# A change to a kernel

A Trainium2 kernel in raw Bass. Each change is traced through the code before it is run; then its result is given, and at the end why.

## The inputs

From the reference program:

~~~python
kernel_name = 'mk_seq_preln_d1_jaxref_r2_fae7c4'
~~~

The reference program's inputs, by name, type and shape:

~~~text
L0_attn_x: float32 [8, 2048, 512]
L0_attn_in_proj_w: float32 [512, 1536]
L0_attn_in_proj_b: float32 [1536]
L0_attn_short_w: float32 [512, 1, 3]
L0_attn_short_b: float32 [512]
L0_attn_fw1: float32 [1, 64]
L0_attn_fb1: float32 [64]
L0_attn_fw2: float32 [64, 128]
L0_attn_fb2: float32 [128]
L0_attn_fw3: float32 [128, 1024]
L0_attn_fb3: float32 [1024]
L0_attn_out_w: float32 [512, 512]
L0_attn_out_b: float32 [512]
L0_ffn_W: float32 [32, 512, 512]
L0_ffn_b: float32 [32, 512]
L0_ffn_ids: int32 [8]
L0_ffn_weights: float32 [8]
~~~

## The kernel

This version passes the check below. Parts that the changes do not touch are left out, as marked.

~~~python
from contextlib import ExitStack
import numpy as np
import concourse.bass as bass
from concourse import mybir
F32 = mybir.dt.float32
F32R = mybir.dt.float32r
I32 = mybir.dt.int32
ALU = mybir.AluOpType
ACT = mybir.ActivationFunctionType
P = 128
B = 8
L = 2048
C = 512
CT = C // P
N1H = P
N2 = L // N1H
N = 2 * L
SLOTS = P
ROWS = 2 * SLOTS
KG = 4
GROUPS = SLOTS // KG
GB = B + 1
# ... lines 23 to 26 left out
def stage_matrices():
    n1 = np.arange(N1H)[:, None, None]
    n2 = np.arange(N2)[None, :, None]
    k1 = np.arange(SLOTS)[None, None, :]
    n = n1 * N2 + n2
    ang = 2 * np.pi * ((n * k1) % N) / N
    sign = np.where(n1[:, :, 0] % 2 == 0, 1.0, -1.0)
    s1 = np.zeros((N1H, N2, SLOTS, 2))
    s1[..., 0] = np.cos(ang)
    s1[..., 1] = -np.sin(ang)
    s1[:, :, 0, 0] = 1.0
    s1[:, :, 0, 1] = sign
    s1x = np.zeros((1, SLOTS, 2))
    ax = 2 * np.pi * (((N - 1) * np.arange(SLOTS)) % N) / N
    s1x[0, :, 0] = np.cos(ax)
    s1x[0, :, 1] = -np.sin(ax)
    s1x[0, 0] = [1.0, -1.0]
    s4 = np.zeros((SLOTS, 2, N2, N1H))
    a4 = ang.transpose(2, 1, 0)
    s4[:, 0] = 2 * np.cos(a4) / N
    s4[:, 1] = -2 * np.sin(a4) / N
    s4[0, 0] = 1.0 / N
    s4[0, 1] = sign.T / N
    m = np.arange(N2)
    a = 2 * np.pi * ((m[:, None] * m[None, :]) % N2) / N2
    c, s = np.cos(a), np.sin(a)
    fwd = np.zeros((2, N2, 2, N2))
    fwd[0, :, 0], fwd[1, :, 0] = c, s
    fwd[0, :, 1], fwd[1, :, 1] = -s, c
    inv = np.zeros((2, N2, 2, N2))
    inv[0, :, 0], inv[1, :, 0] = c, -s
    inv[0, :, 1], inv[1, :, 1] = s, c
    half = N2 // 2
    fsp = np.zeros((2, N2, 2, N2))
    isp = np.zeros((2, N2, 2, N2))
    fsp[0, :, 0, 0] = 1.0
    fsp[0, :, 1, 0] = (-1.0) ** m
    isp[0, 0, 0, :] = 1.0
    isp[1, 0, 0, :] = (-1.0) ** m
    for k in range(1, half):
        fsp[0, :, 0, k], fsp[0, :, 1, k] = c[:, k], -s[:, k]
        isp[0, k, 0, :], isp[1, k, 0, :] = 2 * c[:, k], -2 * s[:, k]
    for k in range(half):
        b = 2 * np.pi * m * (k + 0.5) / N2
        fsp[1, :, 0, half + k], fsp[1, :, 1, half + k] = np.cos(b), -np.sin(b)
        isp[0, half + k, 1, :], isp[1, half + k, 1, :] = 2 * np.cos(b), -2 * np.sin(b)
    def same(f):
        out = np.zeros_like(f)
        out[:, :, 0] = out[:, :, 1] = f[:, :, 0]
# ... lines 76 to 105 stand in the diff
        for stage, lag in stages:
            t = s - lag
            if t >= tiles and not last:
                stage(i + 1, t - tiles)
            elif 0 <= t < tiles:
                stage(i, t)
    for s in range(fill):
        step(0, s, False)
    def one_pass(i, last):
        for s in range(fill, tiles + fill):
            step(i, s, last)
    one_pass(0, False)
    with eng.Fori(1, outer - 1) as i:
        one_pass(i, False)
    one_pass(outer - 1, True)
def old(b, t, n):
    return not (isinstance(b, int) and b * N2 + t < n)
def hyena_adapter_kernel(nc, x, in_w, in_b, short_w, short_b, fw1, fb1, fw2, fb2, fw3, fb3,
                         out_w, out_b, w_ad, b_ad, ids, weights, consts, out):
    ctx = ExitStack()
    spec1 = nc.dram_tensor("spec1", [GB, ROWS * N2, C], F32, kind="Internal").ap()
    spec3 = nc.dram_tensor("spec3", [B, ROWS * N2, C], F32, kind="Internal").ap()
    gate_t = nc.dram_tensor("gate_t", [B, N2, P, C], F32, kind="Internal").ap()
    first_v = nc.dram_tensor("first_v", [B, C], F32, kind="Internal").ap()
    edge_f = nc.dram_tensor("edge_f", [2, P, N2 * C], F32, kind="Internal").ap()
    ad_wt = nc.dram_tensor("ad_wt", [P, CT * C], F32, kind="Internal").ap()
    ad_bias = nc.dram_tensor("ad_bias", [P, C], F32, kind="Internal").ap()
    def sem(name):
        return ctx.enter_context(nc.semaphore(name))
    def mm3(pe, out_ps, w_hi, w_lo, d_hi, d_lo, first, last):
        pe.matmul(out_ps, w_hi, d_hi, start=first, stop=False)
        pe.matmul(out_ps, w_hi, d_lo, start=False, stop=False)
        return pe.matmul(out_ps, w_lo, d_hi, start=False, stop=last)
    def prep():
        with ExitStack() as st:
            def sb(name, shape, dt=F32):
                return st.enter_context(nc.sbuf_tensor(name, shape, dt))
            def ps(name):
                return st.enter_context(nc.psum_tensor(name, [P, C], F32))
# ... lines 145 to 165 left out
            s1 = sb("ps1", [P, N2, ROWS])
            s1x = sb("ps1x", [1, ROWS])
# ... lines 168 to 181 left out
            pA = [ps("pA0"), ps("pA1")]
            pB = [ps("pB0"), ps("pB1")]
# ... lines 184 to 207 left out
            block = st.enter_context(nc.Block())
            LOADS = 15 * 16
            @block.sync
            def _(sp):
# ... lines 212 to 225 left out
                sp.dma_start(s1[:], consts["s1"]).then_inc(loaded, 16)
                sp.dma_start(s1x[:], consts["s1x"]).then_inc(loaded, 16)
# ... lines 228 to 235 left out
                for n2 in range(N2):
                    sp.wait_ge(s1_out, 2 * n2 + 2)
                    for j in range(2):
                        sp.dma_start(spec1[B].rearrange("(j p n) c -> n p j c", j=2, n=N2)[n2][:, j, :],
# ... lines 240 to 246 left out
            @block.gpsimd
            def _(pool):
                pool.memset(ones[:], 1.0).then_inc(zeroed, 1)
                pool.memset(inside[:], 1.0).then_inc(zeroed, 1)
                pool.wait_ge(zeroed, 2)
                pool.memset(inside[:, 0:1], 0.0).then_inc(zeroed, 1)
                pool.memset(inside[:, LP - 1:LP], 0.0).then_inc(zeroed, 1)
                pool.memset(h2[:, 0:1], 0.0).then_inc(zeroed, 1)
                pool.memset(h2[:, LP - 1:LP], 0.0).then_inc(zeroed, 1)
                pool.memset(ht[:, L:L + 1], 0.0).then_inc(zeroed, 1)
                for ct in range(CT):
                    pool.wait_ge(edge_done, 2 * ct + 2)
                    for q, buf in ((0, edge), (1, edge2)):
                        pool.dma_start(edge_f[q].rearrange("p (n c r) -> c p n r", n=N2, c=CT)[ct], buf[:]).then_inc(edge_stored, 16)
                    pool.wait_ge(edge_stored, 32 * (ct + 1))
            @block.scalar
            def _(act):
                act.wait_ge(loaded, LOADS)
                act.activation(h1[:], pos[:], ACT.Gelu, bias=b1c[:], scale=w1c[:]).then_inc(h1_done, 1)
                for q in range(L // C):
                    act.wait_ge(h2_ps, q + 1)
                    act.activation(h2[:, 1 + q * C:1 + (q + 1) * C], pA[q % 2][:], ACT.Gelu, bias=b2c[:]).then_inc(h2_done, 1)
                for e in range(N2 + 2):
                    act.wait_ge(H_ps, e + 1)
                    act.activation(H[:, e, :], pA[e % 2][:], ACT.Copy).then_inc(H_done, 1)
                for ct in range(CT):
                    if ct >= 1:
                        act.wait_ge(edge_done, 2 * ct)
                    for q in range(L // C):
                        act.wait_ge(ht_ps, ct * (L // C) + q + 1)
                        act.activation(ht[:, q * C:(q + 1) * C], pA[q % 2][:], ACT.Identity,
                                       bias=b3c[:, ct:ct + 1]).then_inc(ht_done, 1)
                for n2 in range(N2):
                    for j in range(2):
                        act.wait_ge(s1_ps, 2 * n2 + j + 1)
                        if n2 >= 1:
                            act.wait_ge(s1_stored, 32 * n2)
                        act.activation(s1o[:, j, :], pB[j][:], ACT.Copy).then_inc(s1_out, 1)
            @block.tensor
            def _(pe):
# ... lines 287 to 295 left out
                for e in range(N2 + 2):
                    if e >= 2:
                        pe.wait_ge(H_done, e - 1)
                    cols = slice(e, e + (N1H - 1) * N2 + 1, N2)
# ... lines 300 to 310 left out
                for n2 in range(N2):
                    edge_row = n2 == N2 - 1
                    for j in range(2):
                        if n2 >= 1:
                            pe.wait_ge(s1_out, 2 * n2 + j - 1)
                        mm = pe.matmul(pB[j][:], s1[:, n2, j * P:(j + 1) * P], g[:, n2, :], start=True, stop=not edge_row)
                        if edge_row:
                            mm = pe.matmul(pB[j][:], s1x[:, j * P:(j + 1) * P], g_before[:], start=False, stop=True)
# ... lines 319 to 328 left out
            @block.vector
            def _(dve):
# ... lines 331 to 336 left out
                dve.tensor_tensor(g_before[:], H[0:1, 1, :], tap[0:1, 2, :], ALU.mult).then_inc(g_done, 1)
                for n2 in range(N2):
                    dve.tensor_tensor(g[:, n2, :], H[:, n2, :], tap[:, 0, :], ALU.mult).then_inc(tap_step, 1)
                    for w in (1, 2):
                        dve.tensor_tensor(gx[:, w - 1, :], H[:, n2 + w, :], tap[:, w, :], ALU.mult).then_inc(tap_step, 1)
                    steps += 3
                    for w in (1, 2):
                        dve.wait_ge(tap_step, steps)
                        last = dve.tensor_tensor(g[:, n2, :], g[:, n2, :], gx[:, w - 1, :], ALU.add)
# ... lines 346 to 349 left out
                for ct in range(CT):
# ... lines 351 to 354 left out
                    dve.tensor_tensor_scan(cum[:], ones[:], ht[:, 0:L], 0.0, ALU.mult, ALU.add).then_inc(cum_done, 1)
                    dve.tensor_scalar(edge[:], ht[:, 1:L + 1].rearrange("p (r n) -> p n r", n=N2), tapc[:, ct, 2:3], -1.0,
                                      ALU.mult, ALU.mult).then_inc(edge_done, 1)
                    dve.wait_ge(cum_done, ct + 1)
                    dve.tensor_scalar(edge2[:], cum[:].rearrange("p (r n) -> p n r", n=N2), sbc[:, ct:ct + 1], None,
                                      ALU.mult).then_inc(edge_done, 1)
                for k in range(NIDS):
                    dve.wait_ge(w_in, 32 * (k + 1))
                    if k == 0:
                        dve.tensor_scalar(wsum[:], wload[:], wgt[:, 0:1], None, ALU.mult).then_inc(w_used, 1)
                        dve.tensor_scalar(bsum[:], bload[:], wgt[:, 0:1], None, ALU.mult).then_inc(w_used, 1)
                        continue
                    dve.wait_ge(w_used, 2 * k)
                    dve.scalar_tensor_tensor(wsum[:], wload[:], wgt[:, k:k + 1], wsum[:], ALU.mult, ALU.add).then_inc(w_used, 1)
                    dve.scalar_tensor_tensor(bsum[:], bload[:], wgt[:, k:k + 1], bsum[:], ALU.mult, ALU.add).then_inc(w_used, 1)
# ... lines 370 to 372 left out
    def front():
        with ExitStack() as st:
            def sb(name, shape, dt=F32):
                return st.enter_context(nc.sbuf_tensor(name, shape, dt))
            def ps(name):
                return st.enter_context(nc.psum_tensor(name, [P, C], F32))
            s1h = sb("s1h", [P, N2, ROWS], F32R)
            s1l = sb("s1l", [P, N2, ROWS], F32R)
# ... lines 381 to 405 left out
            psT = [ps("psT0"), ps("psT1")]
            psV = [ps("psV0"), ps("psV1")]
            psS = [ps("psS0"), ps("psS1")]
            psX = [ps("psX0"), ps("psX1")]
# ... lines 410 to 416 left out
            x_in = [sem(f"f_x_in{i}") for i in range(2)]
# ... lines 418 to 438 left out
            block = st.enter_context(nc.Block())
# ... lines 440 to 444 left out
            @block.sync
            def _(sp):
# ... lines 447 to 454 left out
                sp.dma_start(raw[:, 0:N2 * ROWS], consts["s1"].rearrange("p n r -> p (n r)")).then_inc(w_in, 16)
                def load_x(b, t):
# ... lines 457 to 460 left out
                    sp.dma_start(xg[:, slot], x[b].rearrange("(p n) c -> p n c", n=N2)[:, t:t + SUB, :]).then_inc(x_in[slot], 16)
                def store(b, t):
# ... lines 463 to 472 left out
                                     s1o[:, slot, j]).then_inc(s_stored[slot], 16)
                def store_x2(b, t):
                    if t % SUB != SUB - 1:
                        return
                    slot = (t // SUB) % 2
                    sp.wait_ge(x2_out, tile_no(b, t) + 1)
# ... lines 479 to 485 stand in the diff
                sp.wait_ge(v0_out, 16 * B)
            @block.scalar
            def _(act):
                wraw = raw[:, 0:CT * 3 * C].rearrange("p (k c w) -> p k c w", k=CT, w=3)
                act.wait_ge(w_in, 16 * CT)
                act.activation(wvh[:], wraw[:, :, :, 0], ACT.Copy).then_inc(hi_split, 1)
                act.activation(wgh[:], wraw[:, :, :, 2], ACT.Copy).then_inc(hi_split, 1)
                act.wait_ge(w_in, 16 * (CT + 1))
                act.activation(s1h[:].rearrange("p n r -> p (n r)"), raw[:, 0:N2 * ROWS], ACT.Copy).then_inc(hi_split, 1)
                act.wait_ge(small_in, 48)
                def norm(b, t):
# ... lines 497 to 504 left out
                def nt_high(b, t):
# ... lines 506 to 509 left out
                    act.activation(nth[:, g, :, (t % SUB) * P:(t % SUB + 1) * P],
                                   psT[t % 2][:].rearrange("p (k r) -> p k r", k=CT), ACT.Copy).then_inc(nt_hi, 1)
                def v_high(b, t):
# ... lines 513 to 515 left out
                    act.activation(vh[:, t % 2], v[:, t % 2], ACT.Copy).then_inc(v_hi, 1)
                def s_copy(b, t):
                    slot = (t // SUB) % 2
                    act.wait_ge(s_ps, 2 * tile_no(b, t) + 1)
                    if t % SUB == 0 and old(b, t, 2 * SUB):
                        act.wait_ge(s_stored[slot], 32 * (b * (Q // 2) + t // (2 * SUB)))
                    act.activation(s1o[:, slot, 0, t % SUB], psS[0][:], ACT.Copy).then_inc(s_out0, 1)
                def x2_copy(b, t):
                    slot, ct = (t // SUB) % 2, t % SUB
                    act.wait_ge(x2_ps, tile_no(b, t) + 1)
                    if ct == 0 and old(b, t, 2 * SUB):
# ... lines 527 to 533 stand in the diff
                pool.memset(eps[:], EPS).then_inc(power_set, 1)
                pool.memset(minus[:], -1.0).then_inc(power_set, 1)
                pool.wait_ge(w_split, 3)
                pool.wait_ge(power_set, 3)
                def scalars(b, t):
                    if t % SUB:
                        return
                    slot = (t // SUB) % 2
                    n = group_no(b, t)
                    pool.wait_ge(mv_done, (n + 1) * SUB)
                    if old(b, t, 2 * SUB):
                        pool.wait_ge(xn_done, (n - 1) * SUB)
                    pool.tensor_tensor(rstd[:, slot], mv[:, slot, :, 1], eps[:], ALU.add).then_inc(pow_step, 1)
                    pool.tensor_tensor(shift[:, slot], mv[:, slot, :, 0], minus[:], ALU.mult).then_inc(pow_step, 1)
                    pool.wait_ge(pow_step, 3 * n + 2)
                    pool.tensor_tensor(rstd[:, slot], rstd[:, slot], power[:], ALU.pow).then_inc(pow_step, 1)
                    pool.wait_ge(pow_step, 3 * n + 3)
                    pool.tensor_tensor(shift[:, slot], shift[:, slot], rstd[:, slot], ALU.mult).then_inc(norm_ready, 1)
# ... lines 552 to 558 stand in the diff
                pe.wait_ge(small_in, 48)
                def turn(b, t):
                    pe.wait_ge(xn_done, tile_no(b, t) + 1)
                    if old(b, t, 2):
                        pe.wait_ge(nt_lo, tile_no(b, t) - 1)
                    for kt in range(CT):
                        mm = pe.transpose(psT[t % 2][:, kt * P:(kt + 1) * P], xn[:, t % 2, kt * P:(kt + 1) * P], ident[:])
                    mm.then_inc(t_ps, 1)
                def project_v(b, t):
# ... lines 568 to 576 left out
                def project_x2(b, t):
# ... lines 578 to 583 left out
                    mm.then_inc(x2_ps, 1)
                def stage1(b, t):
                    pe.wait_ge(v_lo, tile_no(b, t) + 1)
                    for j in range(2):
                        if old(b, t, 1):
                            pe.wait_ge((s_out0, s_out1)[j], tile_no(b, t))
# ... lines 590 to 596 stand in the diff
                dve.wait_ge(hi_split, 2)
                dve.tensor_tensor(wvl[:], wraw[:, :, :, 0], wvh[:].bitcast(F32), ALU.subtract).then_inc(w_split, 1)
                dve.tensor_tensor(wgl[:], wraw[:, :, :, 2], wgh[:].bitcast(F32), ALU.subtract).then_inc(w_split, 1)
                dve.wait_ge(hi_split, 3)
                dve.tensor_tensor(s1l[:].rearrange("p n r -> p (n r)"), raw[:, 0:N2 * ROWS],
                                  s1h[:].rearrange("p n r -> p (n r)").bitcast(F32), ALU.subtract).then_inc(w_split, 1)
# ... lines 603 to 605 left out
                def moments(b, t):
# ... lines 607 to 610 left out
                    dve.wait_ge(x_in[slot], 16 * (b * (Q // 2) + t // (2 * SUB) + 1))
# ... lines 612 to 619 left out
                def nt_low(b, t):
# ... lines 621 to 627 left out
                def v_bias(b, t):
# ... lines 629 to 631 left out
                    if t == 2:
                        dve.wait_ge(v0_out, 16 * (b + 1))
                    dve.tensor_tensor(v[:, t % 2], psV[t % 2][:], bvr, ALU.add).then_inc(v_done, 1)
                def s_copy(b, t):
                    slot = (t // SUB) % 2
                    dve.wait_ge(s_ps, 2 * tile_no(b, t) + 2)
# ... lines 638 to 656 stand in the diff
            x_in = [sem(f"m_x_in{i}") for i in range(2)]
# ... lines 658 to 663 stand in the diff
            stored = [sem(f"m_stored{i}") for i in range(2)]
            block = st.enter_context(nc.Block())
            T = 2 * GB
            def group(i, t):
                return i * 2 + t // GB
            def data_no(i, t):
# ... lines 670 to 676 stand in the diff
            def _(sp):
                sp.dma_start(mats[:], consts["mid"]).then_inc(small_in, 16)
                def load(i, t):
                    if t % GB:
                        return
                    par = t // GB
                    if not early(i, t):
                        sp.wait_ge(z_ps, (group(i, t) - 1) * B)
                    sp.dma_start(xin[:, par], spec1.rearrange("b (g p) c -> g p b c", p=P)[group(i, t)]
                                 if isinstance(i, int) else
                                 spec1.rearrange("b (g p) c -> g p b c", p=P)[bass.ds(group(i, t), 1)].rearrange(
                                     "g p b c -> (g p) b c")).then_inc(x_in[par], 16)
                def store(i, t):
                    if t % GB != GB - 1:
                        return
                    par = t // GB
                    sp.wait_ge(w_out, data_no(i, t) + 1)
                    sp.dma_start(spec3.rearrange("b (g p) c -> g p b c", p=P)[group(i, t)]
                                 if isinstance(i, int) else
                                 spec3.rearrange("b (g p) c -> g p b c", p=P)[bass.ds(group(i, t), 1)].rearrange(
                                     "g p b c -> (g p) b c"), wo[:, par]).then_inc(stored[par], 16)
                pipelined(sp, GROUPS // 2, T, [(load, 0), (store, 2)])
                for par in range(2):
                    sp.wait_ge(stored[par], 16 * GROUPS // 2)
            @block.tensor
            def _(pe):
                pe.wait_ge(small_in, 16)
                def stage2(i, t):
                    par = t // GB
                    if t % GB == 0:
                        pe.wait_ge(x_in[par], 16 * (i + 1))
                        if not early(i, t, 1):
                            pe.wait_ge(f_done, 2 * group(i, t))
                        for m in (1, 2):
# ... lines 711 to 731 stand in the diff
                    if t % GB:
                        return
                    par = t // GB
# ... lines 735 to 742 stand in the diff
                    par, b = t // GB, t % GB - 1
                    act.wait_ge(w_ps, data_no(i, t) + 1)
# ... lines 745 to 754 stand in the diff
                    n = data_no(i, t)
                    dve.wait_ge(z_ps, n + 1)
# ... lines 757 to 766 stand in the diff
                return st.enter_context(nc.sbuf_tensor(name, shape, dt))
            def ps(name):
                return st.enter_context(nc.psum_tensor(name, [P, C], F32))
            s4 = sb("b_s4", [P, 2, N2, P])
            woh = sb("woh", [P, CT, C], F32R)
            wol = sb("wol", [P, CT, C], F32R)
# ... lines 773 to 776 left out
            v0 = sb("b_v0", [P, CT, B])
            bor = sb("bor", [P, C])
            bfr = sb("bfr", [P, C])
            ident = sb("b_ident", [P, P])
            D = 4
            fin = sb("b_fin", [P, 2, 2, C])
            gin = sb("b_gin", [P, 2, CT, P])
            xin = sb("b_xin", [P, D, C])
# ... lines 785 to 801 left out
            psC = [ps("b_psC0"), ps("b_psC1")]
            psO = [ps("b_psO0"), ps("b_psO1")]
            psT = [ps("b_psT0"), ps("b_psT1")]
            psF = [ps("b_psF0"), ps("b_psF1")]
# ... lines 806 to 814 left out
            x_in = [sem(f"b_x_in{i}") for i in range(D)]
            corr_step = sem("b_corr_step")
            corr_done = sem("b_corr_done")
            xb_done = sem("b_xb_done")
# ... lines 819 to 837 left out
            block = st.enter_context(nc.Block())
            def no(b, t):
                return b * N2 + t
            @block.sync
            def _(sp):
                sp.dma_start(s4[:], consts["s4"].rearrange("(j p) n r -> p j n r", p=P)).then_inc(small_in, 16)
                for q in range(2):
                    sp.dma_start(edge[:, q], edge_f[q].rearrange("p (n c) -> p n c", n=N2)).then_inc(small_in, 16)
                with nc.allow_non_contiguous_dma(reason="4096 words, once"):
                    for ct in range(CT):
                        sp.dma_start(v0[:, ct], first_v.rearrange("b (c p) -> c p b", p=P)[ct]).then_inc(small_in, 16)
                sp.dma_start(bor[:], out_b.rearrange("(a c) -> a c", a=1).partition_broadcast(P)).then_inc(small_in, 16)
                sp.dma_start(bfr[:], ad_bias).then_inc(small_in, 16)
                sp.dma_start(ident[:], consts["ident"]).then_inc(small_in, 16)
                sp.dma_start(raw[:], out_w.rearrange("(k p) c -> p k c", p=P)).then_inc(raw_in, 16)
                sp.wait_ge(lo_split, 1)
                sp.dma_start(raw[:], ad_wt.rearrange("p (k c) -> p k c", k=CT)).then_inc(raw_in, 16)
                def load_conv(b, t):
                    if old(b, t, 2):
                        sp.wait_ge(c_ps, no(b, t) - 1)
                    sp.dma_start(fin[:, t % 2], spec3[b].rearrange("(j p n) c -> n p j c", j=2, n=N2)[t]).then_inc(f_in[t % 2], 16)
                def load_gate(b, t):
                    if old(b, t, 2):
                        sp.wait_ge(o_done, no(b, t) - 1)
                    sp.dma_start(gin[:, t % 2], gate_t[b, t].rearrange("p (c r) -> p c r", c=CT)).then_inc(g_in[t % 2], 16)
                def load_x(b, t):
                    if old(b, t, D):
                        sp.wait_ge(y_done, no(b, t) - D + 1)
                    sp.dma_start(xin[:, t % D], x[b].rearrange("(p n) c -> n p c", n=N2)[t]).then_inc(x_in[t % D], 16)
                pipelined(sp, B, N2, [(load_conv, 0), (load_gate, 0), (load_x, 0)])
            @block.gpsimd
            def _(pool):
# ... lines 870 to 874 left out
                def scalars(b, t):
# ... lines 876 to 879 left out
                    pool.tensor_tensor(r, mv[:, 1:2], eps[:], ALU.add).then_inc(pow_step, 1)
                    pool.tensor_tensor(m, mv[:, 0:1], minus[:], ALU.mult).then_inc(pow_step, 1)
# ... lines 882 to 884 left out
                    pool.tensor_tensor(m, m, r, ALU.mult).then_inc(norm_ready, 1)
                def correct(b, t):
                    if old(b, t, 2):
                        pool.wait_ge(o_done, no(b, t) - 1)
                    pool.sem_inc(passed_pool, 1)
                    v0b = v0[:, :, b:b + 1] if isinstance(b, int) else v0[:, :, bass.ds(b, 1)]
                    pool.tensor_tensor(corr[:, t % 2].rearrange("p (c r) -> p c r", c=CT),
                                       edge[:, 0, t].rearrange("p (c r) -> p c r", c=CT),
# ... lines 893 to 907 stand in the diff
                act.activation(woh[:], raw[:], ACT.Copy).then_inc(hi_split, 1)
                act.wait_ge(raw_in, 32)
                act.activation(wfh[:], raw[:], ACT.Copy).then_inc(hi_split, 1)
                def o_high(b, t):
                    act.wait_ge(o_done, no(b, t) + 1)
                    if old(b, t, 2):
                        act.wait_ge(o_ps, no(b, t) - 1)
                    act.activation(oh[:, t % 2], o[:], ACT.Copy).then_inc(o_hi, 1)
                def norm(b, t):
                    act.wait_ge(norm_ready, no(b, t) + 1)
                    if old(b, t, 2):
                        act.wait_ge(t_ps, no(b, t) - 1)
                    act.activation(z[:, t % 2], y[:, t % 2], ACT.Identity, bias=shift[:, t % 2:t % 2 + 1],
                                   scale=rstd[:, t % 2:t % 2 + 1]).then_inc(z_done, 1)
                def z_high(b, t):
                    act.wait_ge(t_ps, no(b, t) + 1)
                    if old(b, t, 2):
                        act.wait_ge(ff_ps, no(b, t) - 1)
                    act.activation(zh[:, t % 2], psT[t % 2][:], ACT.Copy).then_inc(z_hi, 1)
# ... lines 927 to 933 stand in the diff
            def _(pe):
                pe.wait_ge(small_in, 16 * 10)
                pe.wait_ge(lo_split, 2)
                def conv(b, t):
                    pe.wait_ge(f_in[t % 2], 16 * (b * (N2 // 2) + t // 2 + 1))
                    if old(b, t, 2):
                        pe.wait_ge(a_done, no(b, t) - 1)
                    for ct in range(CT):
                        for j in range(2):
                            mm = pe.matmul(psC[t % 2][:, ct * P:(ct + 1) * P], fin[:, t % 2, j, ct * P:(ct + 1) * P],
                                           s4[:, j, t, :], start=(j == 0), stop=(j == 1))
                    mm.then_inc(c_ps, 1)
                def project(b, t):
# ... lines 947 to 953 left out
                def turn(b, t):
# ... lines 955 to 959 left out
                    mm.then_inc(t_ps, 1)
                def adapt(b, t):
                    pe.wait_ge(z_lo, no(b, t) + 1)
                    if old(b, t, 2):
                        pe.wait_ge(res_done, no(b, t) - 1)
                    for ct in range(CT):
# ... lines 966 to 977 stand in the diff
                    dve.tensor_tensor(corr[:, t % 2], psC[t % 2][:], corr[:, t % 2], ALU.add).then_inc(a_done, 1)
                    dve.wait_ge(a_done, no(b, t) + 1)
                    dve.wait_ge(g_in[t % 2], 16 * (b * (N2 // 2) + t // 2 + 1))
                    if old(b, t, 1):
                        dve.wait_ge(o_lo, no(b, t))
                    dve.tensor_tensor(o[:], corr[:, t % 2], gin[:, t % 2].rearrange("p c r -> p (c r)"),
                                      ALU.mult).then_inc(o_done, 1)
                def o_low(b, t):
                    dve.wait_ge(o_hi, no(b, t) + 1)
                    dve.tensor_tensor(ol[:, t % 2], o[:], oh[:, t % 2].bitcast(F32), ALU.subtract).then_inc(o_lo, 1)
                def residual(b, t):
                    dve.wait_ge(o_ps, no(b, t) + 1)
                    dve.wait_ge(xb_done, no(b, t) + 1)
# ... lines 991 to 993 left out
                    dve.tensor_tensor(y[:, t % 2], psO[t % 2][:], xin[:, t % D], ALU.add).then_inc(y_done, 1)
# ... lines 995 to 1001 left out
                def z_low(b, t):
                    dve.wait_ge(z_hi, no(b, t) + 1)
                    dve.tensor_tensor(zl[:, t % 2], psT[t % 2][:], zh[:, t % 2].bitcast(F32), ALU.subtract).then_inc(z_lo, 1)
                def finish(b, t):
                    dve.wait_ge(ff_ps, no(b, t) + 1)
                    dve.wait_ge(yb_done, no(b, t) + 1)
# ... lines 1008 to 1014 stand in the diff
    back()
_INS = ['L0_attn_x', 'L0_attn_in_proj_w', 'L0_attn_in_proj_b', 'L0_attn_short_w', 'L0_attn_short_b', 'L0_attn_fw1',
        'L0_attn_fb1', 'L0_attn_fw2', 'L0_attn_fb2', 'L0_attn_fw3', 'L0_attn_fb3', 'L0_attn_out_w', 'L0_attn_out_b',
        'L0_ffn_W', 'L0_ffn_b', 'L0_ffn_ids', 'L0_ffn_weights']
def kernel(**inputs):
    import concourse.bacc as _bacc
# ... lines 1021 to 1023 left out
    for name in _INS:
        a = np.ascontiguousarray(inputs[name])
        arrays[f"in_{name}_dram"] = a
        args.append(nc.dram_tensor(f"in_{name}_dram", a.shape, mybir.dt.from_np(a.dtype), kind="ExternalInput").ap())
    for name, a in stage_matrices().items():
        a = np.ascontiguousarray(a)
        arrays[f"const_{name}_dram"] = a
        consts[name] = nc.dram_tensor(f"const_{name}_dram", a.shape, mybir.dt.from_np(a.dtype), kind="ExternalInput").ap()
    out = nc.dram_tensor("out_0_dram", (B, L, C), F32, kind="ExternalOutput").ap()
# ... lines 1033 to 1035 left out
~~~

## The check

Each version is built for the chip and then run in the instruction-level simulator with its race detector on. The run must end, and the outputs must be finite and agree with the reference within bounds. A version can fail by a data race, a semaphore race, a deadlock, NaN or inf, wrong values, a read of memory that it has not written, or a refusal by the build. The simulator fills memory that was never written with NaN and refuses most reads of bytes that still belong to an earlier tile.

## Change 1, to the kernel above

~~~diff
--- before.py
+++ after.py
@@ -76,30 +76,30 @@
         return out
     def cross(f):
         out = np.zeros_like(f)
-        out[:, :, 0] = out[:, :, 1] = f[:, :, 1]
-        return out
-    def turned(f):
-        out = np.zeros_like(f)
-        out[0], out[1] = f[1], -f[0]
+        out[:, :, 0], out[:, :, 1] = -f[:, :, 1], f[:, :, 1]
         return out
     same_sp, cross_sp = same(fsp), cross(fsp)
     same_sp[:, :, 1, 0] = fsp[:, :, 1, 0]
     cross_sp[:, :, :, 0] = 0.0
     def tile(first, rest):
-        out = np.zeros((KG, 2 * N2, KG, 2 * N2))
+        out = np.zeros((2, KG, N2, 2, KG, N2))
         for g in range(KG):
-            out[g, :, g, :] = (first if g == 0 else rest).reshape(2 * N2, 2 * N2)
+            out[:, g, :, :, g, :] = first if g == 0 else rest
         return out.reshape(P, P)
-    kinds = [(fwd, fsp), (same(fwd), same_sp), (cross(fwd), cross_sp), (inv, isp), (turned(inv), turned(isp))]
+    kinds = [(fwd, fsp), (same(fwd), same_sp), (cross(fwd), cross_sp), (inv, isp)]
     mid = np.stack([tile(sp, g) for g, sp in kinds] + [tile(g, g) for g, sp in kinds], axis=1)
     return {
         "pos": np.linspace(0.0, 1.0, L).astype(np.float32).reshape(1, L),
-        "s1": s1.reshape(N1H, N2, ROWS).astype(np.float32),
-        "s1x": s1x.reshape(1, ROWS).astype(np.float32),
-        "s4": s4.reshape(ROWS, N2, N1H).astype(np.float32),
+        "s1": in_groups(s1.reshape(N1H, N2, ROWS), 2).astype(np.float32),
+        "s1x": in_groups(s1x.reshape(1, ROWS), 1).astype(np.float32),
+        "s4": in_groups(s4.reshape(ROWS, N2, N1H), 0).astype(np.float32),
         "mid": mid.astype(np.float32),
         "ident": np.eye(P, dtype=np.float32),
     }
+def in_groups(a, axis):
+    shape = a.shape
+    a = a.reshape(shape[:axis] + (GROUPS, KG, 2) + shape[axis + 1:])
+    return np.ascontiguousarray(a.swapaxes(axis + 1, axis + 2)).reshape(shape)
 def pipelined(eng, outer, tiles, stages):
     fill = max(lag for _, lag in stages)
     def step(i, s, last):
@@ -479,7 +479,7 @@
                     sp.sem_inc(passed_sp, 1)
                     sp.dma_start(gate_t[b].rearrange("n p c -> p n c")[:, t - SUB + 1:t + 1, :],
                                  gto[:, slot].rearrange("p n c r -> p n (c r)")).then_inc(x2_stored[slot], 16)
-                pipelined(sp, B, N2, [(load_x, 0), (store, 6), (store_x2, 8)])
+                pipelined(sp, B, N2, [(load_x, 0), (store, 8), (store_x2, 10)])
                 for slot in range(2):
                     sp.wait_ge(s_stored[slot], 16 * 2 * B * Q // 2)
                     sp.wait_ge(x2_stored[slot], 16 * B * Q // 2)
@@ -527,7 +527,7 @@
                         act.wait_ge(x2_stored[slot], 16 * (b * (Q // 2) + t // (2 * SUB)))
                     act.activation(gto[:, slot, :, ct, :], psX[ct % 2][:].rearrange("p (n r) -> p n r", n=SUB),
                                    ACT.Identity, bias=bgc[:, ct:ct + 1]).then_inc(x2_out, 1)
-                pipelined(act, B, N2, [(norm, 0), (nt_high, 0), (v_high, 1), (x2_copy, 4), (s_copy, 2)])
+                pipelined(act, B, N2, [(nt_high, 2), (v_high, 3), (norm, 1), (x2_copy, 6), (s_copy, 4)])
             @block.gpsimd
             def _(pool):
                 pool.memset(power[:], -0.5).then_inc(power_set, 1)
@@ -552,7 +552,7 @@
                 def v_low(b, t):
                     pool.wait_ge(v_hi, tile_no(b, t) + 1)
                     pool.tensor_tensor(vl[:, t % 2], v[:, t % 2], vh[:, t % 2].bitcast(F32), ALU.subtract).then_inc(v_lo, 1)
-                pipelined(pool, B, N2, [(scalars, 0), (v_low, 1)])
+                pipelined(pool, B, N2, [(scalars, 0), (v_low, 3)])
             @block.tensor
             def _(pe):
                 pe.wait_ge(w_split, 3)
@@ -590,7 +590,7 @@
                         mm = mm3(pe, psS[j][:], s1h[:, t, j * P:(j + 1) * P], s1l[:, t, j * P:(j + 1) * P],
                                  vh[:, t % 2], vl[:, t % 2], True, True)
                         mm.then_inc(s_ps, 1)
-                pipelined(pe, B, N2, [(turn, 0), (project_v, 1), (project_x2, 4), (stage1, 2)])
+                pipelined(pe, B, N2, [(turn, 2), (project_v, 3), (project_x2, 6), (stage1, 4)])
             @block.vector
             def _(dve):
                 wraw = raw[:, 0:CT * 3 * C].rearrange("p (k c w) -> p k c w", k=CT, w=3)
@@ -638,19 +638,22 @@
                     if t % SUB == 0 and old(b, t, 2 * SUB):
                         dve.wait_ge(s_stored[slot], 32 * (b * (Q // 2) + t // (2 * SUB)))
                     dve.tensor_copy(s1o[:, slot, 1, t % SUB], psS[1][:]).then_inc(s_out1, 1)
-                pipelined(dve, B, N2, [(moments, 0), (nt_low, 0), (v_bias, 1), (s_copy, 2)])
+                pipelined(dve, B, N2, [(nt_low, 2), (v_bias, 3), (moments, 0), (s_copy, 4)])
     def middle():
         with ExitStack() as st:
             def sb(name, shape, dt=F32):
                 return st.enter_context(nc.sbuf_tensor(name, shape, dt))
             def ps(name):
                 return st.enter_context(nc.psum_tensor(name, [P, C], F32))
-            mats = sb("mats", [P, 10, P])
+            mats = sb("mats", [P, 8, P])
             xin = sb("m_xin", [P, 2, GB, C])
             spec = sb("m_spec", [P, 2, 2, C])
-            u = sb("m_u", [P, 2, 2, C])
+            zs = sb("m_zs", [P, 2, C])
+            m1 = sb("m_m1", [P, 2, C])
+            m2 = sb("m_m2", [P, 2, C])
+            u = sb("m_u", [P, 2, C])
             wo = sb("m_wo", [P, 2, B, C])
-            psZ = [ps("m_psZ0"), ps("m_psZ1")]
+            psZ = [ps(f"m_psZ{i}") for i in range(4)]
             psF = [ps("m_psF0"), ps("m_psF1")]
             psW = [ps("m_psW0"), ps("m_psW1")]
             small_in = sem("m_small_in")
@@ -658,6 +661,9 @@
             f_ps = sem("m_f_ps")
             f_done = sem("m_f_done")
             z_ps = sem("m_z_ps")
+            zs_done = sem("m_zs_done")
+            m1_done = sem("m_m1_done")
+            m2_done = sem("m_m2_done")
             u_done = sem("m_u_done")
             w_ps = sem("m_w_ps")
             w_out = sem("m_w_out")
@@ -670,7 +676,7 @@
                 return group(i, t) * B + t % GB - 1
             def kind(m, i, t):
                 first = isinstance(i, int) and i == 0 and t < GB
-                return mats[:, m if first else m + 5, :]
+                return mats[:, m if first else m + 4, :]
             def early(i, t, first_groups=2):
                 return isinstance(i, int) and i == 0 and t // GB < first_groups
             @block.sync
@@ -711,21 +717,20 @@
                             pe.matmul(psF[m - 1][:], kind(m, i, t), xin[:, par, B, :], start=True, stop=True).then_inc(f_ps, 1)
                         return
                     n = data_no(i, t)
-                    if not (early(i, t, 1) and t < 3):
-                        pe.wait_ge(u_done, 2 * (n - 1))
-                    pe.matmul(psZ[(t % GB - 1) % 2][:], kind(0, i, t), xin[:, par, t % GB - 1, :],
+                    if not (early(i, t, 1) and t < 5):
+                        pe.wait_ge(zs_done, 2 * (n - 3))
+                    pe.matmul(psZ[(t % GB - 1) % 4][:], kind(0, i, t), xin[:, par, t % GB - 1, :],
                               start=True, stop=True).then_inc(z_ps, 1)
                 def stage3(i, t):
                     if t % GB == 0:
                         return
                     n = data_no(i, t)
                     k = (t % GB - 1) % 2
-                    pe.wait_ge(u_done, 2 * n + 2)
+                    pe.wait_ge(u_done, n + 1)
                     if not (early(i, t, 1) and t < 3):
                         pe.wait_ge(w_out, n - 1)
-                    pe.matmul(psW[k][:], kind(3, i, t), u[:, k, 0, :], start=True, stop=False)
-                    pe.matmul(psW[k][:], kind(4, i, t), u[:, k, 1, :], start=False, stop=True).then_inc(w_ps, 1)
-                pipelined(pe, GROUPS // 2, T, [(stage2, 0), (stage3, 1)])
+                    pe.matmul(psW[k][:], kind(3, i, t), u[:, k, :], start=True, stop=True).then_inc(w_ps, 1)
+                pipelined(pe, GROUPS // 2, T, [(stage2, 0), (stage3, 3)])
             @block.scalar
             def _(act):
                 def spectrum(i, t):
@@ -735,8 +740,18 @@
                     for m in range(2):
                         act.wait_ge(f_ps, 2 * group(i, t) + m + 1)
                         if m == 0 and not early(i, t):
-                            act.wait_ge(u_done, 2 * (group(i, t) - 1) * B)
+                            act.wait_ge(u_done, (group(i, t) - 1) * B)
                         act.activation(spec[:, par, m, :], psF[m][:], ACT.Copy).then_inc(f_done, 1)
+                def swap(i, t):
+                    if t % GB == 0:
+                        return
+                    k = (t % GB - 1) % 2
+                    act.wait_ge(m1_done, data_no(i, t) + 1)
+                    if not (early(i, t, 1) and t < 3):
+                        act.wait_ge(m2_done, data_no(i, t) - 1)
+                    for half in range(2):
+                        act.activation(zs[(1 - half) * 64:(2 - half) * 64, k, :], psZ[(t % GB - 1) % 4][half * 64:(half + 1) * 64, :],
+                                       ACT.Copy).then_inc(zs_done, 1)
                 def out_copy(i, t):
                     if t % GB == 0:
                         return
@@ -745,10 +760,24 @@
                     if b == 0 and not early(i, t):
                         act.wait_ge(stored[par], 16 * i)
                     act.activation(wo[:, par, b, :], psW[b % 2][:], ACT.Copy).then_inc(w_out, 1)
-                pipelined(act, GROUPS // 2, T, [(spectrum, 0), (out_copy, 1)])
+                pipelined(act, GROUPS // 2, T, [(spectrum, 0), (swap, 0), (out_copy, 3)])
+            @block.gpsimd
+            def _(pool):
+                def cross_part(i, t):
+                    if t % GB == 0:
+                        return
+                    par, b = t // GB, t % GB - 1
+                    n = data_no(i, t)
+                    if b == 0:
+                        pool.wait_ge(f_done, 2 * group(i, t) + 2)
+                    if not (early(i, t, 1) and b < 2):
+                        pool.wait_ge(u_done, n - 1)
+                    pool.wait_ge(zs_done, 2 * n + 2)
+                    pool.tensor_tensor(m2[:, b % 2, :], zs[:, b % 2, :], spec[:, par, 1, :], ALU.mult).then_inc(m2_done, 1)
+                pipelined(pool, GROUPS // 2, T, [(cross_part, 0)])
             @block.vector
             def _(dve):
-                def product(i, t):
+                def same_part(i, t):
                     if t % GB == 0:
                         return
                     par, b = t // GB, t % GB - 1
@@ -757,10 +786,19 @@
                     if b == 0:
                         dve.wait_ge(f_done, 2 * group(i, t) + 2)
                     if not (early(i, t, 1) and b < 2):
+                        dve.wait_ge(u_done, n - 1)
+                    dve.tensor_tensor(m1[:, b % 2, :], psZ[b % 4][:], spec[:, par, 0, :], ALU.mult).then_inc(m1_done, 1)
+                def product(i, t):
+                    if t % GB == 0:
+                        return
+                    b = t % GB - 1
+                    n = data_no(i, t)
+                    dve.wait_ge(m1_done, n + 1)
+                    dve.wait_ge(m2_done, n + 1)
+                    if not (early(i, t, 1) and b < 2):
                         dve.wait_ge(w_ps, n - 1)
-                    for m in range(2):
-                        dve.tensor_tensor(u[:, b % 2, m, :], psZ[b % 2][:], spec[:, par, m, :], ALU.mult).then_inc(u_done, 1)
-                pipelined(dve, GROUPS // 2, T, [(product, 0)])
+                    dve.tensor_tensor(u[:, b % 2, :], m1[:, b % 2, :], m2[:, b % 2, :], ALU.add).then_inc(u_done, 1)
+                pipelined(dve, GROUPS // 2, T, [(same_part, 0), (product, 1)])
     def back():
         with ExitStack() as st:
             def sb(name, shape, dt=F32):
@@ -893,15 +931,12 @@
                                        v0b.to_broadcast([P, CT, P]), ALU.mult).then_inc(corr_step, 1)
                     pool.wait_ge(corr_step, no(b, t) + 1)
                     pool.tensor_tensor(corr[:, t % 2], corr[:, t % 2], edge[:, 1, t], ALU.add).then_inc(corr_done, 1)
-                def bias_x(b, t):
-                    pool.wait_ge(x_in[t % D], 16 * (b * (N2 // D) + t // D + 1))
-                    pool.tensor_tensor(xin[:, t % D], xin[:, t % D], bor[:], ALU.add).then_inc(xb_done, 1)
                 def bias_y(b, t):
                     pool.wait_ge(y_done, no(b, t) + 1)
                     if old(b, t, 2):
                         pool.wait_ge(res_done, no(b, t) - 1)
                     pool.tensor_tensor(yb[:, t % 2], y[:, t % 2], bfr[:], ALU.add).then_inc(yb_done, 1)
-                pipelined(pool, B, N2, [(scalars, 1), (correct, 0), (bias_x, 0), (bias_y, 1)])
+                pipelined(pool, B, N2, [(scalars, 2), (bias_y, 2), (correct, 0)])
             @block.scalar
             def _(act):
                 act.wait_ge(raw_in, 16)
@@ -927,7 +962,7 @@
                 def store(b, t):
                     act.wait_ge(res_done, no(b, t) + 1)
                     act.dma_start(out[b].rearrange("(p n) c -> n p c", n=N2)[t], res[:, t % 2]).then_inc(out_stored[t % 2], 16)
-                pipelined(act, B, N2, [(norm, 1), (o_high, 0), (z_high, 1), (store, 3)])
+                pipelined(act, B, N2, [(o_high, 1), (norm, 2), (z_high, 3), (store, 5)])
                 for i in range(2):
                     act.wait_ge(out_stored[i], 16 * B * N2 // 2)
             @block.tensor
@@ -966,12 +1001,15 @@
                         mm = mm3(pe, psF[t % 2][:], zh[:, t % 2, ct * P:(ct + 1) * P], zl[:, t % 2, ct * P:(ct + 1) * P],
                                  wfh[:, ct], wfl[:, ct], ct == 0, ct == CT - 1)
                     mm.then_inc(ff_ps, 1)
-                pipelined(pe, B, N2, [(project, 1), (conv, 0), (adapt, 2), (turn, 1)])
+                pipelined(pe, B, N2, [(conv, 1), (project, 2), (turn, 3), (adapt, 4)])
             @block.vector
             def _(dve):
                 for k, (hi, lo) in enumerate(((woh, wol), (wfh, wfl))):
                     dve.wait_ge(hi_split, k + 1)
                     dve.tensor_tensor(lo[:], raw[:], hi[:].bitcast(F32), ALU.subtract).then_inc(lo_split, 1)
+                def bias_x(b, t):
+                    dve.wait_ge(x_in[t % D], 16 * (b * (N2 // D) + t // D + 1))
+                    dve.tensor_tensor(xin[:, t % D], xin[:, t % D], bor[:], ALU.add).then_inc(xb_done, 1)
                 def gate(b, t):
                     dve.wait_ge(corr_done, no(b, t) + 1)
                     dve.wait_ge(c_ps, no(b, t) + 1)
@@ -1008,7 +1046,7 @@
                     if old(b, t, 2):
                         dve.wait_ge(out_stored[t % 2], 16 * (b * (N2 // 2) + t // 2))
                     dve.tensor_tensor(res[:, t % 2], psF[t % 2][:], yb[:, t % 2], ALU.add).then_inc(res_done, 1)
-                pipelined(dve, B, N2, [(residual, 1), (gate, 0), (o_low, 0), (finish, 2), (z_low, 1)])
+                pipelined(dve, B, N2, [(bias_x, 0), (gate, 1), (o_low, 1), (residual, 2), (z_low, 3), (finish, 4)])
     prep()
     front()
     middle()
~~~

### Trace

1. The hunks in order.
- `cross` gets signs, `turned` goes, and `tile` becomes (2, KG, N2) ordered. `mid` has 8 matrices, and `in_groups` permutes `s1`, `s1x` and `s4`.
- Front: lags move on all five engines.
- Middle: `mats` has 8 slots. New are `zs`, `m1`, `m2`, a smaller `u`, 4 `psZ` banks and 3 semaphores. `swap` is on scalar, `cross_part` on gpsimd, `same_part` and `product` on vector; stage3 is one matmul at lag 3.
- Back: `bias_x` moves from gpsimd to vector, and lags and orders change.

2. Does the row order agree everywhere? ROWS = 256 = 32·4·2, and `in_groups` turns (group, kg, re/im) into (group, re/im, kg). A group is 8 rows × 16 = 128 DRAM rows, ordered (re/im, kg, n2), which is the order of `tile`. `out[:, g, :, :, g, :]` has shape (2,16,2,16), that of `first`. `s1` uses axis 2, `s1x` axis 1, `s4` axis 0. Prep and front read the same `s1`, so spec1[B] and the data agree.

3. Is the algebra the same? m1 = (Zr·Fr, Zi·Fr). zs = (Zi, Zr), and the cross spectrum is (-Fi, Fi), so m2 = (-Zi·Fi, Zr·Fi). The sum is the complex product. For packed slot 0, `same_sp[:, :, 1, 0]` is the Nyquist column and `cross_sp` column 0 is 0, so both real bins are multiplied separately. The inverse is kind 3; the generic ones are m + 4 = 4..7, inside 8 slots. The values hold.

4. `swap` halves: half 0 reads psZ partitions 0..63 and writes zs 64..127; half 1 does the reverse. Each is one start address and 64 partitions at starts 0 or 64. Gpsimd reads only `zs` and `spec`, both SBUF. `same_part` has one PSUM input. PSUM: 4 + 2 + 2 = 8 banks of [128, 512] fp32. Growth in SBUF is small.

5. Can PE overwrite psZ, or scalar and vector meet in one bank? `pe.wait_ge(zs_done, 2 * (n - 3))`: n = 0..3 skip (t < 5). n = 4 waits for 2, both halves of item 0; n = 8 waits for 10, item 4, again bank 0. `swap` first waits `m1_done` ≥ n+1, so vector has left the bank before scalar enters, and zs_done covers both readers. At the last item, n = 255, the wait is 504, items 0..251.

6. Other middle buffers. `zs[k]`: `m2_done` ≥ n-1, item n-2 consumed. `m1` and `m2`: both writers wait `u_done` ≥ n-1, product n-2 done. `u`: `w_ps` ≥ n-1, stage3 n-2 done. `psW`: `w_out` ≥ n-1. `spec` for group g: `u_done` ≥ (g-1)·8, and each product waited for both m1 and m2, so both spec readers of group g-2 are finished. Vector's own read-back of m1 is behind `m1_done` ≥ n+1. Each buffer's reuse has its wait.

7. Does the middle lock? At step t (item n), PE stage2 needs zs of n-4, from scalar step t-4 or earlier. Vector `same_part` needs z_ps n and product n-2, already issued. Scalar `swap` needs m1 n; gpsimd needs zs n. Vector then runs the product of n-1, which needs m2 n-1 and w of n-3. That w comes from PE step t (stage3 lag 3), which needs u n-3 and w_out of n-5. Scalar `out_copy` of n-3 follows `swap` n and needs the same PE step. At a group edge, `spectrum` needs only f_ps and old products. No arrow returns. `stored[par]` ≥ 16·i for group 2 needs SP step 10, before the load at step 18.

8. Front: does vector `nt_low(0)` at step 2, ahead of `moments(2)`, lock? `scalars` needs `mv_done` ≥ (n+1)·SUB. The passing order had `nt_low(0)` in step 0 right after `moments(0)`, and `nt_low(0)` depends on norm(0). `moments` at a group start must therefore make all SUB counts, otherwise the passing code would already hang at step 0. Its body is left out. With that, moments at group start 4n runs after nt_low(4n-2), hence after norm_ready of group n-1, so the mv slot of n-2 is already read.

9. Front relative lags: turn→project_v 1, turn→stage1 2, turn→project_x2 4, copies→stores 4, all as before. Norm(t) is in scalar step t+1, after nt_high(t-1), thus after turn(t-1), so xn[t%2] is free. SP's load at step 12 needs only work on old tiles under its slot wait, and store_x2(3) at step 13 precedes x2_copy(8) in scalar step 14. s_copy(8) in step 12 follows store(3) at SP step 11. First_v's issuer is not printed. Were it `store` at t = 0, SP step 8 would need norm(3), which does not wait for v_bias(2).

10. `pipelined` with larger fills: fill is at most 10 and tiles are 16 or 18, so each t goes to i or i+1 once. The middle's gpsimd has fill 0 and runs 18 steps per pass.

11. Back, step t. SP load_x(t) needs y(t-4), vector step t-2, covered by D = 4. Vector `bias_x(t)` waits `x_in[t % D]`, `residual` waits `xb_done`, and load_x waits `y_done`, so xin is ordered after the move. Gate(t-1) needs corr from gpsimd step t-1 and conv from PE step t, its first stage. Residual(t-2) needs project(t-2), PE step t. Gpsimd scalars(t-2) then feeds norm(t-2), z_high(t-3), z_low(t-3), and adapt(t-4) feeds finish(t-4). bias_y(t-2) waits for res_done of t-4: vector step t, which does not need that bias_y. Correct(t) needs gate(t-2). Store(t-6), scalar step t-1, frees res for finish(t-4). No cycle.

12. Is an implied ordering lost in back? Earlier z_low(t-1) came before residual(t); now residual(t) comes first. `zh` waits ff_ps, `zl` follows z_hi, `ol` follows o_hi, `yb` waits res_done and corr waits o_done, all explicit. `mv` appears unslotted in `scalars`, and whether its rewrite has its own wait is in the left-out lines 995 to 1001. `y` reuse sits in 991 to 993. The printed lines cannot settle either, and show no fault.

13. Weighing: the arithmetic, banks and new handshakes close. The riskiest new access is scalar's read of psZ beside vector's, closed by `act.wait_ge(m1_done, data_no(i, t) + 1)`. The residue is the unprinted `mv` rewrite in back, a possible data race only. A pass is the forecast.

Verdict before the run: it passes the check (chance of passing: 82 in 100).

### Result

The version passed the check.

## Why change 1 passed

A near version failed with a data race:

~~~text
PsumBankConflict: PSUM bank conflict (core 0): DVE READ(m_psZ0) and the earlier Activation READ(m_psZ0) both use PSUM bank 0, partitions 0-31, and nothing orders them: the earlier instruction is Activation instruction #717 and engine DVE is only synchronized with Activation instructions through #716.
Prior Instruction I-5458 : ACT Activation wait:S[m_z_ps]>=1 out=[dt.float32@m_zs_set+65536:[[1024, 64], [1, 512]]] in=[dt.float32@m_psZ0_set:[[512, 64], [1, 512]], 0, 1, 0] func=ActivationFunctionType.Copy  update:S[m_zs_done]++1
[cut]
~~~

From that version to this one:

~~~diff
--- before.py
+++ after.py
@@ -654,5 +654,5 @@
             u = sb("m_u", [P, 2, C])
             wo = sb("m_wo", [P, 2, B, C])
-            psZ = [ps("m_psZ0"), ps("m_psZ1")]
+            psZ = [ps(f"m_psZ{i}") for i in range(4)]
             psF = [ps("m_psF0"), ps("m_psF1")]
             psW = [ps("m_psW0"), ps("m_psW1")]
@@ -718,8 +718,7 @@
                         return
                     n = data_no(i, t)
-                    if not (early(i, t, 1) and t < 3):
-                        pe.wait_ge(m1_done, n - 1)
-                        pe.wait_ge(zs_done, 2 * (n - 1))
-                    pe.matmul(psZ[(t % GB - 1) % 2][:], kind(0, i, t), xin[:, par, t % GB - 1, :],
+                    if not (early(i, t, 1) and t < 5):
+                        pe.wait_ge(zs_done, 2 * (n - 3))
+                    pe.matmul(psZ[(t % GB - 1) % 4][:], kind(0, i, t), xin[:, par, t % GB - 1, :],
                               start=True, stop=True).then_inc(z_ps, 1)
                 def stage3(i, t):
@@ -748,9 +747,9 @@
                         return
                     k = (t % GB - 1) % 2
-                    act.wait_ge(z_ps, data_no(i, t) + 1)
+                    act.wait_ge(m1_done, data_no(i, t) + 1)
                     if not (early(i, t, 1) and t < 3):
                         act.wait_ge(m2_done, data_no(i, t) - 1)
                     for half in range(2):
-                        act.activation(zs[(1 - half) * 64:(2 - half) * 64, k, :], psZ[k][half * 64:(half + 1) * 64, :],
+                        act.activation(zs[(1 - half) * 64:(2 - half) * 64, k, :], psZ[(t % GB - 1) % 4][half * 64:(half + 1) * 64, :],
                                        ACT.Copy).then_inc(zs_done, 1)
                 def out_copy(i, t):
@@ -789,5 +788,5 @@
                     if not (early(i, t, 1) and b < 2):
                         dve.wait_ge(u_done, n - 1)
-                    dve.tensor_tensor(m1[:, b % 2, :], psZ[b % 2][:], spec[:, par, 0, :], ALU.mult).then_inc(m1_done, 1)
+                    dve.tensor_tensor(m1[:, b % 2, :], psZ[b % 4][:], spec[:, par, 0, :], ALU.mult).then_inc(m1_done, 1)
                 def product(i, t):
                     if t % GB == 0:
~~~

The easiest place to break is the pair of reads of one `psZ` bank: vector's `same_part` and scalar's `swap` both read item n. The line that keeps them apart is `act.wait_ge(m1_done, data_no(i, t) + 1)`, since `m1_done` rises when vector's read of that item completes.

The near version had `act.wait_ge(z_ps, data_no(i, t) + 1)` there. Both readers then waited for the item's matmul, and neither for the other's read of that item. The message shows it: Activation #717, `wait:S[m_z_ps]>=1`, reads 64 partitions of `m_psZ0`, and the DVE READ is ordered only through #716. The DVE read is likely item 0's `same_part`, whose `f_done` wait covers only the spectrum copies; a later one would be ordered through PE's old `zs_done` wait.

The opposite direction holds through PE. `pe.wait_ge(zs_done, 2 * (n - 3))` makes the next matmul into the bank follow both halves of item n-4, and `m1_done` before each `swap` makes that count cover vector's read too. Hence the separate PE wait on `m1_done` could go.

The deciding rule is in the message, and the Trainium skill's PSUM page agrees: two engines on one bank and quadrant collide, reads against reads included. This version on a chip: not run.

The trace in hindsight. The forecast was right. Step 5 decided it: "`swap` first waits `m1_done` ≥ n+1, so vector has left the bank before scalar enters". Its counts recompute: n = 4 waits for 2, n = 8 for 10, n = 255 for 504, which is items 0..251. Step 8 rested on the left-out body of `moments`, step 9 in part on unprinted waits and the issuer of `first_v`, and step 12 left the rewrites of `mv` and `y` in back open. The pass settles these doubts for the simulator's check only.

To carry over. When a change adds a second engine that reads a PSUM bank, check that one reader waits for the other's completion, not only for the matmul, and that the semaphore freeing the bank covers both readers.
